# A change to a kernel

A Trainium2 kernel in raw Bass. Each change is traced through the code before it is run; then its result is given, and at the end why.

## The inputs

The reference program's inputs, by name, type and shape:

~~~text
x: float32 [128, 64, 128]
adj: float32 [64, 64]
L0_gnn_Wg0: float32 [128, 128]
L0_gnn_bg0: float32 [128]
L0_gnn_Wg1: float32 [128, 128]
L0_gnn_bg1: float32 [128]
L0_gnn_Wih: float32 [4, 512, 128]
L0_gnn_Whh: float32 [4, 512, 128]
L0_gnn_bih: float32 [4, 512]
L0_gnn_bhh: float32 [4, 512]
L0_ffn_router_w: float32 [32, 128]
L0_ffn_router_b: float32 [32]
L0_ffn_W1: float32 [32, 128, 32]
L0_ffn_b1: float32 [32, 32]
L0_ffn_W2: float32 [32, 32, 128]
L0_ffn_b2: float32 [32, 128]
L1_gnn_W1: float32 [128, 128]
L1_gnn_b1: float32 [128]
L1_gnn_W2: float32 [128, 128]
L1_gnn_b2: float32 [128]
L1_ffn_Wg: float32 [128, 8]
L1_ffn_bg: float32 [8]
L1_ffn_W1: float32 [8, 128, 512]
L1_ffn_b1: float32 [8, 512]
L1_ffn_W2: float32 [8, 512, 128]
L1_ffn_b2: float32 [8, 128]
~~~

## The kernel

This version passes the check below. Parts that the changes do not touch are left out, as marked.

~~~python
from contextlib import ExitStack
import concourse.bass as bass
from concourse import mybir
F32 = mybir.dt.float32
BF16 = mybir.dt.bfloat16
F32R = mybir.dt.float32r
I32 = mybir.dt.int32
ALU = mybir.AluOpType
ACT = mybir.ActivationFunctionType
AX = mybir.AxisListType
P = 128
D = 128
NODES = 64
BATCH = 128
TOK = BATCH * NODES
TILE = 512
NT = TOK // TILE
RING = 4
LAG = 3
GROUP = 4
SKIPS = 4
AFTER = 3
# ... lines 23 to 26 left out
EPS = 1e-5
SHIFTS = 24
BESIDE_LSTM = (5, 5, 4, 4)
BESIDE_FFN = ((2, 8),)
LEAF = 16
BIG = 2.0 ** 100
HALF_EXPONENT = float(0x1fbd1df5)
class Chain:
    def __init__(self, engine, sem):
        self.engine, self.sem, self.n = engine, sem, 0
    def made(self, ins):
        self.n += 1
        ins.then_inc(self.sem, 1)
        return self.n
    def wait(self, n):
        self.engine.wait_ge(self.sem, n)
    def __call__(self, ins):
        self.wait(self.made(ins))
    def restart(self):
        self.engine.sem_clear(self.sem)
        self.n = 0
def build(nc, xT, adj, adjT, wg, bg0, bg1, wihT, whhT, bih, bhh, rwT, rb, f0w1, f0b1, f0w2, f0b2,
          g1w, g1b1, g1b2, wgate, bgate, f1w1, f1b1, f1w2, f1b2, outT):
    with ExitStack() as ctx:
        def sb(name, shape, dt=F32):
            return ctx.enter_context(nc.sbuf_tensor(name, shape, dt))
        def sem(name):
            return ctx.enter_context(nc.semaphore(name))
        X = sb("X", [P, TOK])
        with ExitStack() as first:
            Hh, WL, W11, W21, W10, W20 = (first.enter_context(nc.sbuf_tensor(name, shape, F32)) for name, shape in (
                ("Hh", [P, TOK]),
                ("WL", [P, 2, SKIPS, 4, D]),
                ("W11", [P, E1, H1]), ("W21", [P, E1, C1, D]),
                ("W10", [P, C0, P]), ("W20", [P, C0, D])))
        W11H, W21H = sb("W11H", [P, E1, H1], F32R), sb("W21H", [P, E1, C1, D], F32R)
        W11L = sb("W11L", [P, E1, H1], F32R)
        NXH, NXL = sb("NXH", [P, GROUP, TILE], F32R), sb("NXL", [P, GROUP, TILE], F32R)
        HIDH, HIDL = sb("HIDH", [P, RING, TILE], F32R), sb("HIDL", [P, RING, TILE], F32R)
        W21L = sb("W21L", [P, E1, C1, D], F32R)
        WG = sb("WG", [P, 2, D])
        BG = sb("BG", [P, 2, D])
        WIH, WHH = WL[:, 0], WL[:, 1]
        BL = sb("BL", [P, 2, SKIPS, 4])
        RW = sb("RW", [P, E0])
        RB = sb("RB", [P, E0])
# ... lines 73 to 77 left out
        WGATE = sb("WGATE", [P, E1])
        BGATE = sb("BGATE", [P, E1])
# ... lines 80 to 92 left out
        MIX_A = sb("MIX_A", [P, P])
        MIX_U = sb("MIX_U", [P, P])
        MIX_UT = sb("MIX_UT", [P, P])
        CX = sb("CX", [P, GROUP, TILE])
        SQ = sb("SQ", [P, GROUP, TILE])
        RS = sb("RS", [P, GROUP, TILE])
        NX = sb("NX", [P, GROUP, TILE])
        PS = ctx.enter_context(nc.psum_tensor("PS", [P, 8, TILE], F32))
        LG = sb("LG", [P, GROUP * 4, E0])
# ... lines 102 to 104 left out
        RSTD = sb("RSTD", [P, GROUP * 4])
        OHT = RS[0:E0, :, :]
# ... lines 107 to 111 left out
        WB, PR = SQ[:, 0:2, :], SQ[:, 2:4, :]
        BLS = sb("BLS", [P, SKIPS, 4])
        GT = (CX, SQ)
        CC, TC, HS = RS[:, 0:2, :], RS[:, 2:4, :], NX[:, 0:2, :]
        bl_sum = sem("bl_sum")
        ld_adj, ld_x, ld_g, ld_w = sem("ld_adj"), sem("ld_x"), sem("ld_g"), sem("ld_w")
        ADJ = sb("ADJ", [NODES, NODES])
        ADJT = sb("ADJT", [NODES, NODES])
        mix_zero = sem("mix_zero")
        WLOADS = [
# ... lines 122 to 128 left out
        GLOADS = [(WG[:, :, :], wg), (BG[:, 0, :], bg0.partition_broadcast(P)), (BG[:, 1, :], bg1.partition_broadcast(P))]
        N_LOADS = len(WLOADS)
        G_LOADS = len(GLOADS) + 2
        QB = sb("QB", [P, NODES])
        YQ = sb("YQ", [NODES, 1])
        YB = sb("YB", [P, 1])
        QT = sb("QT", [NODES, NODES])
        sc = sb("sc", [P, 24])
        VC = sb("VC", [NODES, 4])
        ROW = sb("ROW", [P, NODES])
        OFF = sb("OFF", [P, NODES + 1])
        RSQ = sb("RSQ", [P, NODES])
        NE2 = sb("NE2", [P, 2, NODES])
        TMP = sb("TMP", [NODES, 2, NODES])
        HALF = NODES // 2
        CF = sb("CF", [P, 2, HALF])
        SCRATCH = sb("SCRATCH", [P, 15 * 3 * NODES])
        XB = SCRATCH[:, 0:HALF * SHIFTS].rearrange("p (i k) -> p i k", k=SHIFTS)
        GER = SCRATCH[:, HALF * SHIFTS:HALF * SHIFTS + 2 * NODES].rearrange("p (a b) -> p a b", a=2)
        STEPS0, STEPS1 = (SCRATCH[0:NODES, 1024 + 64 * k:1088 + 64 * k].rearrange("p (i a c) -> p i a c", a=2, c=2)
                          for k in range(2))
        TERMS = SCRATCH[0:NODES, 1152:1152 + 8 * LEAF].rearrange("p (c i a b) -> p c i a b", c=2, a=2, b=2)
        LAM = sb("LAM", [P, SHIFTS])
        REC = sb("REC", [P, SHIFTS])
        CNT = sb("CNT", [P, SHIFTS])
        ZZ = sb("ZZ", [NODES, 2, NODES])
        V6 = sb("V6", [NODES, 3, 2])
        AE = sb("AE", [NODES, 3])
        SC3 = sb("SC3", [NODES, 3, 3])
        lf = sb("lf", [NODES, 42, LEAF + 1])
        UU = sb("UU", [NODES, 2, NODES])
# ... lines 160 to 165 left out
        S = {}
        LN = "mean cent sq var sd rec spread norm "
# ... lines 168 to 173 left out
        L = {(p, n): sem(f"lstm{p}_{n}") for p in range(1, SKIPS + 1) for n in ("gate", "act", "fc", "ig", "c", "tc", "h")}
        stored = sem("stored")
        block = ctx.enter_context(nc.Block())
        def tok(t, n=TILE):
            return bass.ds(t * TILE, n)
        def plan(p):
            windows = NODES // p
            batches = {1: 8, 2: 16, 3: 16, 4: 32}[p]
            return windows, batches, BATCH // batches // 2
        BLOCK = 32
        def window(p, i, u, t):
            windows, batches, _ = plan(p)
            if p == 1:
                return Hh[:, bass.ds((i * 2 + u) * TILE, TILE)].rearrange("q (w b) -> q w b", b=batches)
            block, first = (i * 2 + u, 0) if batches == BLOCK else (i, u * batches)
            view = Hh[:, bass.ds(block * (BLOCK * NODES), BLOCK * NODES)].rearrange("q (n b) -> q n b", b=BLOCK)
            return view[:, t:t + (windows - 1) * p + 1:p, first:first + batches]
        def wide(x, p):
            windows, batches, _ = plan(p)
            return x[:, 0:windows * batches].rearrange("q (w b) -> q w b", b=batches)
        def by_batch(i, u):
            view = Hh[:, bass.ds(i * (BLOCK * NODES), BLOCK * NODES)].rearrange("q (n b) -> q b n", b=BLOCK)
            return view[:, u * (TILE // NODES):(u + 1) * (TILE // NODES), :]
        def batches_of(x):
            return x.rearrange("q (b n) -> q b n", n=NODES)
        GATES = (0, 2, 1, 3)
        def first_step(t):
            return 1 + 7 * t // 2
        def tiles_at(i, after):
            return [t for t in range(NT) if i - first_step(t) == after]
        assert first_step(NT - 1) + 7 <= NODES - 3
        @block.sync
        def _(sp):
            sp.dma_start(ADJ[:, :], adj).then_inc(ld_adj, 16)
            sp.dma_start(ADJT[:, :], adjT).then_inc(ld_adj, 16)
            for k in range(4):
                sp.dma_start(X[:, k * TOK // 4:(k + 1) * TOK // 4], xT[:, k * TOK // 4:(k + 1) * TOK // 4])\
                  .then_inc(ld_x, 16)
            for dst, src in GLOADS:
                sp.dma_start(dst, src).then_inc(ld_g, 16)
            sp.wait_ge(mix_zero, 1)
            for r in range(2):
                blk = slice(r * NODES, (r + 1) * NODES)
                sp.dma_start(MIX_A[blk, blk], adjT).then_inc(ld_g, 16)
            for dst, src in WLOADS:
                sp.dma_start(dst, src).then_inc(ld_w, 16)
            sp.wait_ge(mixes_ready, 1)
            for m, (mix, u) in enumerate(((MIX_U, 0), (MIX_UT, 1))):
                for r in range(2):
                    blk = slice(r * NODES, (r + 1) * NODES)
                    sp.dma_start(mix[blk, blk], UU[:, u, :]).then_inc(mixes_ready, 16)
            with sp.Fori(0, NT) as t:
                sp.wait_ge(S["f1", "out"], t + 1)
                sp.dma_start(outT[:, tok(t)], X[:, tok(t)]).then_inc(stored, 16)
            sp.wait_ge(stored, 16 * NT)
        @block.gpsimd
        def _(pool):
            g = nc.gpsimd
            ch = Chain(pool, adj_chain)
            g.memset(ident[:, :], 0.0)
            g.memset(ones[:, :], 1.0)
            g.memset(mean_w[:, :], 1.0 / D)
            g.memset(eps_c[:, 0:1], EPS)
            g.memset(eps_c[:, 1:2], 1e-30)
            ch(g.memset(MIX_A[:, :], 0.0))
            ch(g.affine_select(out=ident[:, :], in_=ident[:, :], compare_op=ALU.not_equal, fill=1.0, base=0,
                               pattern=[[-1, P]], channel_multiplier=1))
            g.drain().then_inc(consts, 1)
            g.nop().then_inc(mix_zero, 1)
            g.memset(ident_b[:, :], 0.0)
            g.memset(neg_sel[:, :, :], -BIG)
            g.memset(sel1[:, :, :, :], 1.0)
            g.memset(GW3[:, :, :, :], 0.0)
            g.iota(iota_e[:, :], [[1, E0]], base=-64, channel_multiplier=0, allow_small_or_imprecise_dtypes=True)
            g.iota(iota_k[:, :], [[1, SHIFTS]], base=1, channel_multiplier=0, allow_small_or_imprecise_dtypes=True)
            g.iota(iota_p[:, :], [[1, 1]], base=0, channel_multiplier=1, allow_small_or_imprecise_dtypes=True)
            g.memset(MIX_U[:, :], 0.0)
            ch(g.memset(MIX_UT[:, :], 0.0))
            g.affine_select(out=ident_b[:, :], in_=ident_b[:, :], compare_op=ALU.not_equal, fill=1.0, base=0,
                            pattern=[[-1, P]], channel_multiplier=1)
            ch(g.affine_select(out=neg_sel[:, :, :], in_=neg_sel[:, :, :], compare_op=ALU.is_ge, fill=0.0, base=0,
                               pattern=[[P, C0], [1, P]], channel_multiplier=-H0))
            ch(g.affine_select(out=neg_sel[:, :, :], in_=neg_sel[:, :, :], compare_op=ALU.is_gt, fill=0.0, base=H0,
                               pattern=[[-P, C0], [-1, P]], channel_multiplier=H0))
            for u in range(GROUP):
                ch(g.affine_select(out=sel1[:, u, :, :], in_=sel1[:, u, :, :], compare_op=ALU.is_ge, fill=0.0,
                                   base=-32 * u, pattern=[[-3, E1], [0, P]], channel_multiplier=1))
                ch(g.affine_select(out=sel1[:, u, :, :], in_=sel1[:, u, :, :], compare_op=ALU.is_gt, fill=0.0,
                                   base=32 * u + 3, pattern=[[3, E1], [0, P]], channel_multiplier=-1))
            g.drain().then_inc(consts, 1)
            pool.wait_ge(L[SKIPS, "h"], 2 + 2 * SKIPS * plan(SKIPS)[2])
            with pool.Fori(0, NT // GROUP) as i:
                for u in range(GROUP):
                    x = batches_of(X[:, tok(i * GROUP + u)])
                    g.tensor_tensor(x, x, by_batch(i, u), ALU.add).then_inc(S["f0", "res"], 1)
            with pool.Fori(0, NT // GROUP) as i:
                for u in range(GROUP):
                    pool.wait_ge(S["f0", "norm"], i * GROUP + u + 1)
                    g.tensor_copy(Hh[:, tok(i * GROUP + u)], NX[:, u, :]).then_inc(S["f0", "kept"], 1)
            g.nop().then_inc(S["f0", "room"], GROUP)
            with pool.Fori(0, NT // GROUP) as i:
                for u in range(GROUP):
                    t = i * GROUP + u
                    pool.wait_ge(S["f0", "relu"], i * GROUP + u + 1)
                    g.tensor_tensor(X[:, tok(t)], X[:, tok(t)], SQ[:, u, :], ALU.add).then_inc(S["f0", "room"], 1)
            pool.wait_ge(S["f0", "room"], GROUP + NT)
            g.nop().then_inc(S["f0", "out"], 1)
            for k, (w, high, low) in enumerate(((W11[:, :, :], W11H[:, :, :], W11L[:, :, :]),
                                                (W21[:, :, :, :], W21H[:, :, :, :], W21L[:, :, :, :]))):
                g.tensor_copy(high, w).then_inc(S["f1", "split"], 1)
                pool.wait_ge(S["f1", "split"], 2 * k + 1)
                g.tensor_tensor(low, w, high.bitcast(F32), ALU.subtract).then_inc(S["f1", "split"], 1)
        @block.vector
        def _(dve):
            v = nc.vector
            ch = Chain(dve, eig_v)
            dve.wait_ge(consts, 1)
            dve.wait_ge(ld_adj, 32)
            pe_n = [0]
            act_n = [0]
            def ask_pe(ins):
                pe_n[0] += 1
                ins.then_inc(eig_req, 1)
                dve.wait_ge(eig_pe, pe_n[0])
            def ask(ins):
                pe_n[0] += 1
                ins.then_inc(eig_req, 1)
            def root_twice(ins, x, out, tmp, step=None):
                act_n[0] += 1
                ins.then_inc(eig_sq, 1)
                if step is not None:
                    gnn_beside_root(step)
                dve.wait_ge(eig_act, act_n[0])
                ch(v.reciprocal(tmp, out))
                ch(v.scalar_tensor_tensor(out, tmp, x, out, ALU.mult, ALU.add))
            def blocks(x):
                return x.rearrange("p (q d) -> p q d", q=TILE // P)
            def row_bias(row):
                return row.unsqueeze(1).to_broadcast([P, TILE // P, D])
            def done(n, t):
                dve.wait_ge(S["g0", n], t + 1)
            def gnn_beside_row(step):
                if step == 0:
                    dve.wait_ge(ld_x, 64)
                    dve.wait_ge(ld_g, 16 * G_LOADS)
                for t in tiles_at(step, 1):
                    done("mean", t)
                    v.tensor_tensor(CX[:, t % 4, :], X[:, tok(t)], PS[:, 2, :], ALU.subtract).then_inc(S["g0", "cent"], 1)
                for t in tiles_at(step, 6):
                    done("y2", t)
                    v.tensor_tensor(blocks(SQ[:, t % 4, :]), blocks(PS[:, 6, :]), row_bias(BG[:, 1, :]), ALU.add)\
                     .then_inc(S["g0", "y2s"], 1)
                for t in tiles_at(step, 3):
                    done("sd", t)
                    cols = slice(4 * (t % 4), 4 * (t % 4) + 4)
                    v.reciprocal(RSTD[:, cols], RSTD[:, cols]).then_inc(S["g0", "rec"], 1)
            def gnn_beside_root(step):
                for t in tiles_at(step, 3):
                    done("rec", t)
                    done("y1", t)
                    for q in range(TILE // P):
                        last = v.scalar_tensor_tensor(SQ[:, t % 4, q * P:(q + 1) * P], PS[:, 4, q * P:(q + 1) * P],
                                                      RSTD[:, 4 * (t % 4) + q:4 * (t % 4) + q + 1], BG[:, 0, :],
                                                      ALU.mult, ALU.add)
                    last.then_inc(S["g0", "y1s"], 1)
            LOW, UP = slice(0, NODES), slice(NODES, P)
            def s(k):
                return sc[LOW, k:k + 1]
            def both(k):
                return sc[:, k:k + 1]
            def absolute(out, x):
                return v.scalar_tensor_tensor(out, x, -1.0, x, ALU.mult, ALU.max)
# ... lines 346 to 365 left out
            def lrow(k, a=0, b=LEAF):
                return lf[:, k, a:b]
            def one(k):
                return lf[:, k, 0:1]
# ... lines 370 to 398 left out
                def after(n):
                    yield
                    lc.wait(n)
# ... lines 402 to 525 left out
            DR, ER, EP = ROW[LOW, :], OFF[LOW, 1:], OFF[LOW, 0:NODES]
# ... lines 527 to 564 left out
                joint = st.made(v.scalar_tensor_tensor(XB[UP, HALF - 1, :], REC[UP, :], NE2[UP, 0, HALF:HALF + 1],
                                                       XB[UP, HALF - 1, :], ALU.mult, ALU.add))
                yield
                st.wait(joint)
                negative = st.made(v.tensor_scalar(XB, XB, 0.0, None, ALU.is_lt))
                yield
                st.wait(negative)
                counted = st.made(v.tensor_reduce(CNT[:, :], XB.rearrange("p i k -> p k i"), AX.X, ALU.add))
                yield
                st.wait(counted)
                moved = st.made(v.tensor_scalar(REC[LOW, :], CNT[UP, :], -1.0, None, ALU.mult))
                yield
                st.wait(moved)
                flagged = st.made(v.scalar_tensor_tensor(CNT[LOW, :], CNT[LOW, :], iota_p[:, 0:1], REC[LOW, :],
                                                         ALU.subtract, ALU.is_le))
                yield
                st.wait(flagged)
                place = st.made(v.tensor_reduce(s(4), CNT[LOW, :], AX.X, ALU.add))
                yield
                st.wait(place)
                st(v.scalar_tensor_tensor(s(2), s(4), s(3), s(2), ALU.mult, ALU.add))
                st(v.tensor_scalar(s(3), s(3), 1.0 / (SHIFTS + 1), None, ALU.mult))
                st(v.tensor_copy(sc[UP, 2:4], sc[LOW, 2:4]))
            def bisect_and_sweep(passes, sweeps):
                with dve.Fori(0, passes):
                    st = Chain(dve, sturm_v)
                    lc = Chain(dve, leaf_v)
                    st.restart()
                    lc.restart()
                    counting = halves(st)
                    def sturm_step():
                        next(counting, None)
                    for _ in leaf_sweeps(lc, sweeps):
                        sturm_step()
                    for _ in counting:
                        pass
            def at(st, n, g, u=0, per=1):
                dve.wait_ge(S[st, n], g * (GROUP * per) + u + 1)
            def centre(st, g):
                for u in range(GROUP):
                    at(st, "mean", g, u)
                    v.tensor_tensor(CX[:, u, :], X[:, tok(g * GROUP + u)], PS[:, u, :], ALU.subtract)\
                     .then_inc(S[st, "cent"], 1)
            def normalise(st, g):
                dve.wait_ge(S[st, "sd"], g + 1)
                v.reciprocal(RSTD[:, :], RSTD[:, :]).then_inc(S[st, "rec"], 1)
                for u in range(GROUP):
                    at(st, "spread", g, u)
                    v.tensor_tensor(NX[:, u, :], CX[:, u, :], PS[:, 4 + u, :], ALU.mult).then_inc(S[st, "norm"], 1)
            dve.wait_ge(ld_w, 16 * N_LOADS)
            v.tensor_tensor(BLS[:, :, :], BL[:, 0, :, :], BL[:, 1, :, :], ALU.add).then_inc(bl_sum, 1)
            def passes_beside_lstm():
                st = Chain(dve, sturm_v)
                lc = Chain(dve, leaf_v)
                for sweeps in BESIDE_LSTM:
                    counting = halves(st)
                    for _ in leaf_sweeps(lc, sweeps):
                        next(counting, None)
                        yield
                    for _ in counting:
                        yield
            eigenvalues = passes_beside_lstm()
            def beside_lstm(pieces):
                for _ in range(pieces):
                    next(eigenvalues, None)
            for p in range(1, SKIPS + 1):
                windows, batches, pairs = plan(p)
                cols = windows * batches
                v.nop().then_inc(L[p, "h"], 2)
                for i in range(pairs):
                    for t in range(p):
                        pieces = 3 if t == 0 else 7 if p == 3 else 10
                        for u in range(2):
                            n = i * (2 * p) + (2 * t + u)
                            gate = lambda k: GT[u][:, k, 0:cols]
                            c, tc = CC[:, u, 0:cols], TC[:, u, 0:cols]
                            beside_lstm(pieces)
                            dve.wait_ge(L[p, "act"], n + 3)
                            if t == 0:
                                v.tensor_tensor(c, gate(0), gate(2), ALU.mult).then_inc(L[p, "c"], 1)
                            else:
                                v.tensor_tensor(c, c, gate(1), ALU.mult).then_inc(L[p, "fc"], 1)
                                v.tensor_tensor(gate(0), gate(0), gate(2), ALU.mult).then_inc(L[p, "fc"], 1)
                                dve.wait_ge(L[p, "fc"], i * (4 * (p - 1)) + 4 * (t - 1) + 2 * u + 2)
                                v.tensor_tensor(c, c, gate(0), ALU.add).then_inc(L[p, "c"], 1)
                        for u in range(2):
                            n = i * (2 * p) + (2 * t + u)
                            beside_lstm(pieces)
                            dve.wait_ge(L[p, "tc"], n + 1)
                            h = window(p, i, u, p - 1) if t == p - 1 else wide(HS[:, u, :], p)
                            v.tensor_tensor(h, wide(GT[u][:, 3, :], p), wide(TC[:, u, :], p), ALU.mult)\
                             .then_inc(L[p, "h"], 1)
            for _ in eigenvalues:
                pass
            def first_of(eq, one, width, peak, source, small):
                iota = iota_e[:, 0:width].unsqueeze(1).to_broadcast([P, GROUP * 4, width])
                def spread(x):
                    return x.unsqueeze(2).to_broadcast([P, GROUP * 4, width])
                small(v.tensor_reduce(M16[:, peak, :], source, AX.X, ALU.max))
                small(v.tensor_tensor(eq, source, spread(M16[:, peak, :]), ALU.is_ge))
                small(v.tensor_tensor(eq, eq, iota, ALU.mult))
                small(v.tensor_reduce(M16[:, 5, :], eq, AX.X, ALU.min))
                small(v.tensor_tensor(one, spread(M16[:, 5, :]), iota, ALU.is_equal))
            dve.wait_ge(L[SKIPS, "h"], 2 + 2 * SKIPS * plan(SKIPS)[2])
            def inverse(g):
                dve.wait_ge(S["f0", "sd"], g + 1)
                v.reciprocal(RSTD[:, :], RSTD[:, :]).then_inc(S["f0", "rec"], 1)
            def logits(g):
                for u in range(GROUP):
                    at("f0", "spread", g, u)
                    v.tensor_tensor(NX[:, u, :], CX[:, u, :], PS[:, 4 + u, :], ALU.mult).then_inc(S["f0", "norm"], 1)
                dve.wait_ge(S["f0", "lg"], g + 1)
                v.tensor_tensor(LG[:, :, :], PS[:, 4, :].rearrange("p (b e) -> p b e", e=E0),
                                RB[:, :].unsqueeze(1).to_broadcast([P, GROUP * 4, E0]), ALU.add)\
                 .then_inc(S["f0", "lgs"], 1)
            def choice(g):
                dve.wait_ge(S["f0", "lgs"], g + 1)
                first_of(EQ0[:, :, :], ONE0[:, :, :], E0, 0, LG[:, :, :], Chain(dve, S["f0", "small"]))
                v.nop().then_inc(S["f0", "oh"], 1)
            centre("f0", 0)
            inverse(0)
            with dve.Fori(0, NT // GROUP - 1) as g:
                dve.sem_clear(S["f0", "small"])
                logits(g)
                centre("f0", g + 1)
                choice(g)
                inverse(g + 1)
                dve.wait_ge(S["f0", "kept"], g * GROUP + GROUP)
            dve.sem_clear(S["f0", "small"])
            logits(NT // GROUP - 1)
            choice(NT // GROUP - 1)
            dve.wait_ge(S["f0", "kept"], NT)
            for passes, sweeps in BESIDE_FFN:
                bisect_and_sweep(passes, sweeps)
            lam = s(17)
            ch(v.tensor_scalar(s(5), s(3), (SHIFTS + 1) / 2.0, None, ALU.mult))
            ch(v.tensor_tensor(lam, s(2), s(5), ALU.add))
# ... lines 702 to 707 left out
            CUTS = slice(LEAF - 1, 3 * LEAF, LEAF)
            BELOW = slice(LEAF, 3 * LEAF + 1, LEAF)
            def three(k, per=1):
                return SCRATCH[LOW, k * 3 * NODES:(k + per) * 3 * NODES].rearrange("p (m j) -> p m j", m=3)
            D3, E3, P3, NE3, QQ, RR = three(0), three(1), three(2), three(3, 2), three(5, 2), three(7, 2)
            GM, EQ, CD, CU, ZD, ZU = (three(k) for k in range(9, 15))
# ... lines 714 to 736 left out
            def ends(t, i):
                return t[:, :, i:2 * NODES - i:last - 2 * i]
# ... lines 739 to 776 left out
            def cut(c, torn, sign, live):
                ch(v.tensor_scalar(s(6), ER[:, c:c + 1], 0.0, 0.5, ALU.is_ge, ALU.subtract))
                ch(v.tensor_scalar(s(6), s(6), 2.0, None, ALU.mult))
                ch(v.scalar_tensor_tensor(s(7), ZD[:, 0, c + 1:c + 2], s(6), ZD[:, 0, c:c + 1], ALU.mult, ALU.add))
                ch(v.tensor_scalar(sign, s(7), 0.0, 0.5, ALU.is_lt, ALU.subtract))
                ch(absolute(ZU[:, 0, 0:2], ZD[:, torn, c:c + 2]))
                ch(v.tensor_reduce(s(7), ZU[:, 0, 0:2], AX.X, ALU.max))
                ch(v.tensor_tensor(s(7), s(7), ER[:, c:c + 1], ALU.mult))
                ch(absolute(s(7), s(7)))
                ch(v.tensor_tensor(live, s(7), s(18), ALU.is_gt))
# ... lines 787 to 793 left out
            def choose(out, a, b, flag):
                ch(v.tensor_tensor(s(2), a, b, ALU.subtract))
                ch(v.scalar_tensor_tensor(out, s(2), flag, b, ALU.mult, ALU.add))
# ... lines 797 to 806 left out
            dve.wait_ge(S["f0", "out"], 1)
            with dve.Fori(0, NT // GROUP) as g:
                centre("g1", g)
                normalise("g1", g)
# ... lines 811 to 826 left out
            def spread(x):
                return x.unsqueeze(2).to_broadcast([P, GROUP * 4, E1])
            def by_tile(x):
                return x.rearrange("p (u q) e -> p u q e", u=GROUP)
            def part(k):
                return GW3[:, :, :, k:3 * E1:3].rearrange("p q u e -> p u q e")
            GATE = (
# ... lines 834 to 848 left out
            DEVIATION = (
# ... lines 850 to 858 left out
            WEIGHTS = (
# ... lines 860 to 902 left out
                if k == 95:
                    v.tensor_copy(part(2), by_tile(rest)).then_inc(S["f1", "w3"], 1)
                if k == CHUNKS - C1:
                    dve.wait_ge(S["f1", "wT"], n + 1)
                    v.tensor_copy(WT3[:, :], PS[:, 3, :]).then_inc(S["f1", "wTs"], 1)
            CHUNKS = GROUP * E1 * C1
            def main(g, n):
                for k in range(CHUNKS + LAG):
                    if k < CHUNKS:
                        at("f1", "act", g, k, E1 * C1)
                        v.tensor_tensor(HIDL[:, k % RING, :], NX[:, k % RING, :], HIDH[:, k % RING, :].bitcast(F32),
                                        ALU.subtract).then_inc(S["f1", "low"], 1)
                    ke = (k - LAG) // C1
                    if k >= LAG and (k - LAG) % C1 == C1 - 1:
                        u, e = ke // E1, ke % E1
                        at("f1", "used", g, ke * C1 + C1 - 1, E1 * C1)
                        at("f1", "wbs", g, ke, E1)
                        v.scalar_tensor_tensor(PR[:, e % 2, :], PS[:, 6 + e % 2, :], B21[:, e:e + 1], WB[:, e % 2, :],
                                               ALU.add, ALU.mult).then_inc(S["f1", "prod"], 1)
                        at("f1", "prod", g, ke + 2, E1)
                        last = v.tensor_tensor(X[:, tok(g * GROUP + u)], X[:, tok(g * GROUP + u)], PR[:, e % 2, :], ALU.add)
                        if e == E1 - 1:
                            last.then_inc(S["f1", "out"], 1)
                    if n is not None:
                        prepare(k, n)
            dve.wait_ge(S["g1", "out"], NT)
            dve.wait_ge(S["f1", "split"], 4)
            v.nop().then_inc(S["f1", "prod"], 2)
            for k in range(CHUNKS + 2):
                prepare(k, 0, (3, 4, 5, 6))
            with dve.Fori(0, NT // GROUP - 1) as g:
                main(g, g + 1)
            main(NT // GROUP - 1, None)
        @block.scalar
        def _(act):
            a = nc.scalar.activation
            for n in range(1 + NODES - 2):
                act.wait_ge(eig_sq, n + 1)
                x, out = (sc[0:NODES, 3:4], sc[0:NODES, 4:5]) if n == 0 else (sc[:, 8:9], sc[:, 9:10])
                a(out, x, ACT.Sqrt, bias=eps_c[0:NODES if n == 0 else P, 1:2]).then_inc(eig_act, 1)
                for t in tiles_at(n - 1, 7):
                    act.wait_ge(S["g0", "m2"], t + 1)
                    a(by_batch(t // GROUP, t % GROUP), batches_of(PS[:, 7, :]), ACT.Relu).then_inc(S["g0", "out"], 1)
                for t in tiles_at(n - 1, 4):
                    act.wait_ge(S["g0", "m1"], t + 1)
                    a(RS[:, t % 4, :], PS[:, 5, :], ACT.Relu).then_inc(S["g0", "g"], 1)
                for t in tiles_at(n - 1, 1):
                    act.wait_ge(S["g0", "cent"], t + 1)
                    a(SQ[:, t % 4, :], CX[:, t % 4, :], ACT.Square).then_inc(S["g0", "sq"], 1)
                for t in tiles_at(n - 1, 2):
                    act.wait_ge(S["g0", "var"], t + 1)
                    a(RSTD[:, 4 * (t % 4):4 * (t % 4) + 4], PS[:, 2, 0:4], ACT.Sqrt, bias=eps_c[:, 0:1])\
                        .then_inc(S["g0", "sd"], 1)
            def at(st, n, g, u=0, per=1):
                act.wait_ge(S[st, n], g * (GROUP * per) + u + 1)
            def squares(st, g):
                for u in range(GROUP):
                    at(st, "cent", g, u)
                    a(SQ[:, u, :], CX[:, u, :], ACT.Square).then_inc(S[st, "sq"], 1)
            def deviations(st, g):
                at(st, "var", g, GROUP - 1)
                a(RSTD[:, :], PS[:, 4, 0:GROUP * 4], ACT.Sqrt, bias=eps_c[:, 0:1]).then_inc(S[st, "sd"], 1)
            act.wait_ge(bl_sum, 1)
            a(warm[:, :], eps_c[:, 0:1], ACT.Sigmoid)
            for p in range(1, SKIPS + 1):
                windows, batches, pairs = plan(p)
                cols = windows * batches
                if p > 1:
                    act.wait_ge(L[p - 1, "h"], 2 + 2 * (p - 1) * plan(p - 1)[2])
                nc.scalar.nop().then_inc(L[p, "act"], 2)
                with act.Fori(0, pairs) as i:
                    for t in range(p):
                        for u in range(2):
                            n = i * (2 * p) + (2 * t + u)
                            act.wait_ge(L[p, "h"], n + 1)
                            for m, k in enumerate(GATES):
                                if k == 1 and t == 0:
                                    continue
                                per = i * (2 * (4 * p - 1)) + ((0 if t == 0 else 6 + 8 * (t - 1)) + u * (3 if t == 0 else 4))
                                act.wait_ge(L[p, "gate"], per + (m + 1 if t or m < 2 else m))
                                last = a(GT[u][:, k, 0:cols], PS[:, 4 * u + k, 0:cols], ACT.Tanh if k == 2 else ACT.Sigmoid,
                                         bias=BLS[:, p - 1, k:k + 1])
                            last.then_inc(L[p, "act"], 1)
                        for u in range(2):
                            n = i * (2 * p) + (2 * t + u)
                            act.wait_ge(L[p, "c"], n + 1)
                            a(TC[:, u, 0:cols], CC[:, u, 0:cols], ACT.Tanh).then_inc(L[p, "tc"], 1)
            a(warm[:, :], eps_c[:, 0:1], ACT.Sqrt)
            def statistics(g):
                squares("f0", g)
                at("f0", "var", g, GROUP - 1)
                a(RSTD[:, :], PS[:, 0, 0:GROUP * 4], ACT.Sqrt, bias=eps_c[:, 0:1]).then_inc(S["f0", "sd"], 1)
            def flags(g):
                for u in range(GROUP):
                    at("f0", "ohT", g, u)
                    a(NOT0[:, tok(g * GROUP + u)], PS[0:E0, 4 + u, :], ACT.Copy, scale=-1.0, bias=1.0)\
                        .then_inc(S["f0", "nots"], 1)
            statistics(0)
            with act.Fori(0, NT // GROUP - 1) as g:
                statistics(g + 1)
                flags(g)
            flags(NT // GROUP - 1)
            nc.scalar.nop().then_inc(S["f0", "bank"], GROUP)
            act.wait_ge(S["f0", "nots"], NT)
            with act.Fori(0, NT // GROUP) as g:
                for u in range(GROUP):
                    a(OHT[:, u, :], NOT0[:, tok(g * GROUP + u)], ACT.Copy, scale=-1.0, bias=1.0)\
                        .then_inc(S["f0", "flags"], 1)
                for k in range(GROUP * C0 + AFTER):
                    if k < GROUP * C0:
                        at("f0", "hid", g, k, C0)
                        if k >= 4:
                            at("f0", "o", g, k - 4, C0)
                        a(CX[:, k % 4, :], PS[:, k % 4, :], ACT.Relu, bias=B10[:, k % C0:k % C0 + 1])\
                            .then_inc(S["f0", "act"], 1)
                    if k >= C0 + AFTER - 1 and (k - AFTER + 1) % C0 == 0:
                        u = (k - AFTER + 1) // C0 - 1
                        at("f0", "fin", g, u)
                        at("f0", "room", g, u)
                        a(SQ[:, u, :], PS[:, 4 + u, :], ACT.Relu).then_inc(S["f0", "relu"], 1)
                        at("f0", "relu", g, u)
                        nc.scalar.nop().then_inc(S["f0", "bank"], 1)
            with act.Fori(0, NT // GROUP) as g:
                squares("g1", g)
                deviations("g1", g)
                for u in range(GROUP):
                    at("g1", "m1", g, u)
                    a(RS[:, u, :], PS[:, 4 + u, :], ACT.Relu, bias=G1B1[:, 0:1]).then_inc(S["g1", "g"], 1)
            CHUNKS = GROUP * E1 * C1
            def prepare(k, n, banks=(3, 3, 3, 3)):
                for u in range(GROUP):
                    if k == 11 * u + 2:
                        at("f1", "cent", n, u)
                        a(RS[:, u, :], CX[:, u, :], ACT.Square).then_inc(S["f1", "sq"], 1)
                    if k == 11 * u + 6:
                        at("f1", "var", n, u)
                        a(RSTD[:, 4 * u:4 * u + 4], PS[:, banks[u], 0:4], ACT.Copy).then_inc(S["f1", "vars"], 1)
# ... lines 1040 to 1061 left out
            for k in range(CHUNKS + 1):
                prepare(k, 0, (3, 4, 5, 6))
            with act.Fori(0, NT // GROUP - 1) as g:
                main(g, g + 1)
            main(NT // GROUP - 1, None)
        @block.tensor
        def _(pe):
# ... lines 1069 to 1072 left out
            def asked():
                requests[0] += 1
                pe.wait_ge(eig_req, requests[0])
            def variance(out, squares):
                for q in range(TILE // P):
                    last = mm(out[:, q:q + 1], squares[:, q * P:(q + 1) * P], mean_w[:, 0:1], start=True, stop=True)
                return last
            def spread(out, u):
                for q in range(TILE // P):
                    b = 4 * u + q
                    last = mm(out[:, q * P:(q + 1) * P], RSTD[:, b:b + 1].broadcast_to([P, P]), ident[:, :],
                              start=True, stop=True)
                return last
            def used(n, t):
                if t:
                    pe.wait_ge(S["g0", n], t)
            def made(n, t):
                pe.wait_ge(S["g0", n], t + 1)
            def by_blocks(bank, src, weight, t, n):
                for q in range(TILE // P):
                    last = mm(PS[:, bank, q * P:(q + 1) * P], src[:, t % 4, q * P:(q + 1) * P], weight, start=True, stop=True)
                last.then_inc(S["g0", n], 1)
            def gnn_after_row(step):
                for t in tiles_at(step, 6):
                    made("y2s", t)
                    used("out", t)
                    by_blocks(7, SQ, MIX_A[:, :], t, "m2")
                for t in tiles_at(step, 5):
                    made("g", t)
                    used("y2s", t)
                    by_blocks(6, RS, WG[:, 1, :], t, "y2")
                for t in tiles_at(step, 0):
                    used("sd", t)
                    mm(PS[:, 2, :], mean_w[:, :], X[:, tok(t)], start=True, stop=True).then_inc(S["g0", "mean"], 1)
                for t in tiles_at(step, 2):
                    used("y1s", t)
                    by_blocks(4, CX, WG[:, 0, :], t, "y1")
                    made("sq", t)
                    variance(PS[:, 2, 0:4], SQ[:, t % 4, :]).then_inc(S["g0", "var"], 1)
                for t in tiles_at(step, 3):
                    made("y1s", t)
                    used("g", t)
                    by_blocks(5, SQ, MIX_A[:, :], t, "m1")
            asked()
            mm(PS[0:NODES, 0, 0:NODES], ones[0:NODES, 0:NODES], TMP[:, 1, :], start=True, stop=True).then_inc(eig_pe, 1)
            for i in range(NODES):
                asked()
                mm(PS[:, 0, i:NODES], YQ[:, 0:1].broadcast_to([NODES, P]), QB[0:NODES, i:], start=True, stop=True)\
                    .then_inc(eig_pe, 1)
                if i == 0:
                    pe.wait_ge(ld_x, 64)
                    pe.wait_ge(ld_g, 16 * G_LOADS)
                if i < NODES - 2:
                    gnn_after_row(i)
                if i == NODES - 2:
                    mm(PS[0:NODES, 1, 0:NODES], QB[0:NODES, :], I64, start=True, stop=True)
            def at(st, n, g, u=0, per=1):
                pe.wait_ge(S[st, n], g * (GROUP * per) + u + 1)
            def moments(st, g):
                for u in range(GROUP):
                    mm(PS[:, u, :], mean_w[:, :], X[:, tok(g * GROUP + u)], start=True, stop=True)\
                        .then_inc(S[st, "mean"], 1)
                for u in range(GROUP):
                    at(st, "sq", g, u)
                    variance(PS[:, 4, 4 * u:4 * u + 4], SQ[:, u, :]).then_inc(S[st, "var"], 1)
                pe.wait_ge(S[st, "rec"], g + 1)
                for u in range(GROUP):
                    spread(PS[:, 4 + u, :], u).then_inc(S[st, "spread"], 1)
            def by_tokens(st, g, src, ready, weight, bank, made):
                for u in range(GROUP):
                    at(st, ready, g, u)
                    for q in range(TILE // P):
                        last = mm(PS[:, bank + u, q * P:(q + 1) * P], src[:, u, q * P:(q + 1) * P], weight,
                                  start=True, stop=True)
                    last.then_inc(S[st, made], 1)
            def gnn(st, weights, mixes):
                with pe.Fori(0, NT // GROUP) as g:
                    moments(st, g)
                    by_tokens(st, g, NX, "norm", weights[:, 0, :], 0, "y1")
                    pe.wait_ge(mixes_ready, 1 + 4 * 16)
                    by_tokens(st, g, SQ, "y1s", mixes[0][:, :], 4, "m1")
                    by_tokens(st, g, RS, "g", weights[:, 1, :], 0, "y2")
                    by_tokens(st, g, SQ, "y2s", mixes[1][:, :], 4, "m2")
                    at(st, "out", g, GROUP - 1)
            pe.wait_ge(rows_read, 1)
            pe.wait_ge(S["g0", "out"], NT)
            pe.wait_ge(ld_w, 16 * N_LOADS)
            for p in range(1, SKIPS + 1):
                windows, batches, pairs = plan(p)
                if p > 1:
                    pe.wait_ge(L[p - 1, "h"], 2 + 2 * (p - 1) * plan(p - 1)[2])
                with pe.Fori(0, pairs) as i:
                    for t in range(p):
                        for u in range(2):
                            n = i * (2 * p) + (2 * t + u)
                            gates = [k for k in GATES if t or k != 1]
                            pe.wait_ge(L[p, "act"], n + 1)
                            for k in gates:
                                ins = mm(wide(PS[:, 4 * u + k, :], p), WIH[:, p - 1, k, :], window(p, i, u, t),
                                         start=True, stop=(t == 0))
                                if t == 0:
                                    ins.then_inc(L[p, "gate"], 1)
                            if t:
                                pe.wait_ge(L[p, "h"], n + 1)
                                for k in gates:
                                    mm(wide(PS[:, 4 * u + k, :], p), WHH[:, p - 1, k, :], wide(HS[:, u, :], p),
                                       start=False, stop=True).then_inc(L[p, "gate"], 1)
            pe.wait_ge(L[SKIPS, "h"], 2 + 2 * SKIPS * plan(SKIPS)[2])
            def statistics(g):
                pe.wait_ge(S["f0", "res"], g * GROUP + GROUP)
                for u in range(GROUP):
                    mm(PS[:, u, :], mean_w[:, :], X[:, tok(g * GROUP + u)], start=True, stop=True)\
                        .then_inc(S["f0", "mean"], 1)
                for u in range(GROUP):
                    at("f0", "sq", g, u)
                    variance(PS[:, 0, 4 * u:4 * u + 4], SQ[:, u, :]).then_inc(S["f0", "var"], 1)
            def logits(g):
                pe.wait_ge(S["f0", "rec"], g + 1)
                for u in range(GROUP):
                    spread(PS[:, 4 + u, :], u).then_inc(S["f0", "spread"], 1)
                for u in range(GROUP):
                    at("f0", "norm", g, u)
                    for q in range(TILE // P):
                        b = 4 * u + q
                        last = mm(PS[:, 4, b * E0:(b + 1) * E0], NX[:, u, q * P:(q + 1) * P], RW[:, :],
                                  start=True, stop=True)
                last.then_inc(S["f0", "lg"], 1)
            def flags(g):
                pe.wait_ge(S["f0", "oh"], g + 1)
                for u in range(GROUP):
                    for q in range(TILE // P):
                        last = mm(PS[0:E0, 4 + u, q * P:(q + 1) * P], ONE0[:, 4 * u + q, :], ident[:, :],
                                  start=True, stop=True)
                    last.then_inc(S["f0", "ohT"], 1)
                pe.wait_ge(S["f0", "nots"], g * GROUP + GROUP)
            statistics(0)
            with pe.Fori(0, NT // GROUP - 1) as g:
                logits(g)
                statistics(g + 1)
                flags(g)
            logits(NT // GROUP - 1)
            flags(NT // GROUP - 1)
            pe.wait_ge(S["f0", "kept"], NT)
            def experts(g):
                LAG = 2
                for k in range(GROUP * C0 + LAG):
                    if k < GROUP * C0:
                        u, c = k // C0, k % C0
                        if k >= 4:
                            at("f0", "act", g, k - 4, C0)
                        mm(PS[:, k % 4, :], W10[:, c, :], Hh[:, tok(g * GROUP + u)], start=True, stop=False)
                        mm(PS[:, k % 4, :], neg_sel[:, c, :], NOT0[:, tok(g * GROUP + u)], start=False, stop=True)\
                            .then_inc(S["f0", "hid"], 1)
                    if k >= LAG:
                        j = k - LAG
                        u, c = j // C0, j % C0
                        if c == 0:
                            at("f0", "bank", g, u)
                        at("f0", "act", g, j, C0)
                        mm(PS[:, 4 + u, :], W20[:, c, :], CX[:, j % 4, :], start=(c == 0), stop=False)\
                            .then_inc(S["f0", "o"], 1)
                        if c == C0 - 1:
                            at("f0", "flags", g, u)
                            mm(PS[:, 4 + u, :], B20[:, :], OHT[:, u, :], start=False, stop=True)\
                                .then_inc(S["f0", "fin"], 1)
            with pe.Fori(0, NT // GROUP - 1) as g:
                experts(g)
            asked()
# ... lines 1241 to 1252 left out
            CHUNKS = GROUP * E1 * C1
            def product(out, wh, wl, xh, xl, start, stop):
                mm(out, wh, xh, start=start, stop=False)
                mm(out, wl, xh, start=False, stop=False)
                return mm(out, wh, xl, start=False, stop=stop)
# ... lines 1258 to 1315 left out
            for k in range(CHUNKS):
                prepare(k, 0, (3, 4, 5, 6))
            with pe.Fori(0, NT // GROUP - 1) as g:
                main(g, g + 1)
            main(NT // GROUP - 1, None)
def kernel(x, adj, L0_gnn_Wg0, L0_gnn_bg0, L0_gnn_Wg1, L0_gnn_bg1, L0_gnn_Wih, L0_gnn_Whh, L0_gnn_bih, L0_gnn_bhh,
           L0_ffn_router_w, L0_ffn_router_b, L0_ffn_W1, L0_ffn_b1, L0_ffn_W2, L0_ffn_b2, L1_gnn_W1, L1_gnn_b1,
           L1_gnn_W2, L1_gnn_b2, L1_ffn_Wg, L1_ffn_bg, L1_ffn_W1, L1_ffn_b1, L1_ffn_W2, L1_ffn_b2):
    import numpy as np
    import concourse.bacc as bacc
    from concourse.bass_utils import run_bass_kernel_spmd
    def n(a):
        return np.asarray(a)
    def lstm_w(w):
        return n(w).transpose(2, 0, 1).reshape(D, SKIPS, 4, D)
    def lstm_b(b):
        return n(b).reshape(SKIPS, 4, D).transpose(2, 0, 1)
    arrays = dict(
        xT=n(x).reshape(TOK, D).T, adj=n(adj), adjT=n(adj).T,
# ... lines 1335 to 1347 left out
    args = [nc.dram_tensor(k, a.shape, mybir.dt.from_np(a.dtype), kind="ExternalInput").ap()
            for k, a in arrays.items()]
    args.append(nc.dram_tensor("outT", (D, TOK), F32, kind="ExternalOutput").ap())
# ... lines 1351 to 1354 left out
~~~

## The check

Each version is built for the chip and then run in the instruction-level simulator with its race detector on. The run must end, and the outputs must be finite and agree with the reference within bounds. A version can fail by a data race, a semaphore race, a deadlock, NaN or inf, wrong values, a read of memory that it has not written, or a refusal by the build. The simulator fills memory that was never written with NaN and refuses most reads of bytes that still belong to an earlier tile.

## Change 1, to the kernel above

~~~diff
--- before.py
+++ after.py
@@ -261,8 +261,9 @@
                 ch(g.affine_select(out=sel1[:, u, :, :], in_=sel1[:, u, :, :], compare_op=ALU.is_gt, fill=0.0,
                                    base=32 * u + 3, pattern=[[3, E1], [0, P]], channel_multiplier=-1))
             g.drain().then_inc(consts, 1)
-            pool.wait_ge(L[SKIPS, "h"], 2 + 2 * SKIPS * plan(SKIPS)[2])
-            with pool.Fori(0, NT // GROUP) as i:
+            halves_of = NT // GROUP // plan(SKIPS)[2]
+            for i in range(NT // GROUP):
+                pool.wait_ge(L[SKIPS, "h"], 2 + 2 * SKIPS * (i // halves_of + 1))
                 for u in range(GROUP):
                     x = batches_of(X[:, tok(i * GROUP + u)])
                     g.tensor_tensor(x, x, by_batch(i, u), ALU.add).then_inc(S["f0", "res"], 1)
@@ -968,7 +969,7 @@
                 windows, batches, pairs = plan(p)
                 cols = windows * batches
                 if p > 1:
-                    act.wait_ge(L[p - 1, "h"], 2 + 2 * (p - 1) * plan(p - 1)[2])
+                    act.wait_ge(L[p - 1, "act"], 2 + 2 * (p - 1) * plan(p - 1)[2])
                 nc.scalar.nop().then_inc(L[p, "act"], 2)
                 with act.Fori(0, pairs) as i:
                     for t in range(p):
@@ -1159,9 +1160,10 @@
             pe.wait_ge(ld_w, 16 * N_LOADS)
             for p in range(1, SKIPS + 1):
                 windows, batches, pairs = plan(p)
-                if p > 1:
-                    pe.wait_ge(L[p - 1, "h"], 2 + 2 * (p - 1) * plan(p - 1)[2])
                 with pe.Fori(0, pairs) as i:
+                    if p > 1:
+                        before = 2 * (p - 1) * plan(p - 1)[2] // pairs
+                        pe.wait_ge(L[p - 1, "h"], i * before + (before + 2))
                     for t in range(p):
                         for u in range(2):
                             n = i * (2 * p) + (2 * t + u)
~~~

### Trace

1. Hunks in order.
   - Pool: the residual add becomes an unrolled loop over i, with `halves_of` and a staged wait on `L[SKIPS, "h"]`. It touches X, Hh and `S["f0","res"]`.
   - ACT: the wait at the head of each LSTM stage moves from `L[p-1,"h"]` to `L[p-1,"act"]`, before the nop that adds 2 to `L[p,"act"]`. It touches CX/SQ (as GT), RS (as TC) and the PSUM banks.
   - PE: one wait for the full `L[p-1,"h"]` becomes a wait per pair. It touches Hh and PSUM banks 0-7.

2. Sizes. `plan` gives (windows, batches, pairs) of (64,8,8), (32,16,4), (21,16,4), (16,32,2). The final h counts are 18, 18, 26, 18. NT // GROUP = 4, so `halves_of` = 2.

3. Pool. The waits are 10, 10, 18, 18. Can i=1 read block 1 too early? For p=4, `window` uses block `i*2+u`, so pair 0 writes blocks 0 and 1. It brings h to 2+8 = 10. Pair 1 owns blocks 2 and 3 and ends at 18. `by_batch(i, u)` reads block i only. X still has this one writer here, and PE waits for `res`. It closes on the counts.

4. PE Hh reads.
   - p=2: before = 2*1*8//4 = 4, so the waits are 6, 10, 14, 18. At 6, p=1 pairs 0 and 1 have written 512-column tiles 0-3, which is block 0, and p=2 pair 0 reads block 0.
   - p=3: before = 4, waits 6 to 18, block i to block i.
   - p=4: before = 12, waits 14 and 26. At 14, p=3 blocks 0 and 1 are done, exactly what pair 0 reads.
   
   The last value equals each total, so there is no deadlock, and the data dependence holds.

5. PSUM. May PE overwrite a bank that ACT is still reading from stage p-1? PE waits `L[p,"act"] >= n+1`. The first 2 come from ACT's nop, behind `act.wait_ge(L[p - 1, "act"], ...)`. For p=2 that is 2+16 = 18, the completion of the last gate activation. That closes the banks. HS is safe too, because those activations followed PE's last reads of HS.

6. GT. Stage p writes `GT[u][:, k, 0:cols]` from ACT. The last reader in stage p-1 is DVE's `v.tensor_tensor(h, wide(GT[u][:, 3, :], p), wide(TC[:, u, :], p), ALU.mult)`. What orders that read before ACT's new write? Take p=1 to p=2. ACT's last gate activation, n=15, needed h >= 16, so it covers 14 multiplies. The final two, n=14 and n=15, remain. The new ACT wait counts ACT's own work and covers neither.

7. ACT's next wait is `act.wait_ge(L[p, "h"], n + 1)`: 1 for u=0, 2 for u=1. Both are met by DVE's `v.nop().then_inc(L[p, "h"], 2)`. That nop directly follows the issue of the n=15 multiply, with no `dve.wait_ge(L[p-1,"h"], ...)` between. The Trainium skill's PSUM page states that a nop runs on the sequencer, which waits only for earlier instructions to be dispatched, and its increment is no completion signal. So h of stage 2 can reach 2 while the n=15 multiply is reading SQ[:,3,:] and TC[:,1,:].

8. Does the `gate` wait supply the missing order? PE's first p=2 matmuls now require `L[1,"h"] >= 6`, not 18, and `L[2,"act"]`, which comes from ACT. Neither includes h 17 or 18. ACT at n=1 then writes GT[1][:,3,0:512], the same SQ bytes that the n=15 multiply reads. The n=0 write of CX[:,3,:] lacks a printed closing line against the n=14 multiply, though left-out waits in `leaf_sweeps` or `halves` might cover that one. Nothing stands between the n=15 multiply and the nop. Before the change, ACT's wait for `L[p-1,"h"]` = 18 ordered both.

9. TC. ACT's tanh into TC waits for `L[p,"c"]`, raised by a stage-p DVE instruction queued behind the multiply on a strict FIFO engine. This waits on a datapath completion, unlike the nop, so TC is not the weak point. The same GT gap recurs at p=2 to 3, where PE needs h >= 6 of 18, and at 3 to 4, 14 of 26.

10. Ranking. Counts, blocks, banks and the pool wait agree. The fault is the write-after-read on GT at each stage boundary, ordered only by a DVE nop. In time the multiply may well finish first, since several activations precede the GT[1] gate-3 write, so values would probably stay right. A detector that follows semaphore order should still report CX/SQ as unordered between DVE and ACT. The forecast is a data race; the remaining doubt is whether the detector grants the nop engine order.

Verdict before the run: it fails with a data race (chance of passing: 22 in 100).

### Result

The version failed with a data race.

~~~text
RaceCondition: Single-core race (core 0)
WRITE(SQ) without proper synchronization with prior op READ(SQ) which is DVE instruction #1809, but this WRITE is only synchronized with DVE instructions through #1807.
Prior Instruction I-3034 : DVE TensorTensor wait:S[lstm1_tc]>=16 out=[dt.float32@Hh_set+7680:[[8192, 128], [1, 512]]] in=[dt.float32@SQ_set+1536:[[2048, 128], [1, 512]], dt.float32@RS_set+1536:[[2048, 128], [1, 512]]] op=AluOpType.mult  update:S[lstm1_h]++1
Current Instruction I-9199 : ACT Activation wait:S[lstm2_gate]>=R[Activation_tmp_9196] out=[dt.float32@SQ_set+1536:[[2048, 128], [1, 512]]] in=[dt.float32@PS_set+3584:[[4096, 128], [1, 512]], dt.float32@BLS_set+7:[[16, 128], [1, 1]], 1, 0] func=ActivationFunctionType.Sigmoid  update:S[lstm2_act]++1
~~~

## Trying a fix

Steps 6 to 8 found it. I-3034, waiting for `lstm1_tc` >= 16, is the n=15 multiply, DVE #1809; I-9199 overwrites SQ+1536 covered only through #1807. The DVE nop that opens each stage must follow the completed multiplies, so the new wait goes there, for every p > 1.

~~~diff
--- before.py
+++ after.py
@@ -632,4 +632,6 @@
                 windows, batches, pairs = plan(p)
                 cols = windows * batches
+                if p > 1:
+                    dve.wait_ge(L[p - 1, "h"], 2 + 2 * (p - 1) * plan(p - 1)[2])
                 v.nop().then_inc(L[p, "h"], 2)
                 for i in range(pairs):
~~~

ACT's first gate activation of stage p needs `L[p, "h"]` >= 1, which only the nop supplies, now after 18, 18 or 26 in the previous stage. That orders CX, SQ and RS. DVE waits only for its own issued work, so no cycle arises, and PE's early matmuls and the pool's staged adds stay. The remaining risk is a hidden race in the PE or pool hunks, whose printed counts and blocks agree. Chance of passing: 88 in 100.

The patched version passed the check.

The run confirms the wait before the nop, and with it the PE and pool hunks as they stand together; no run tested either hunk alone, and the patched version was not run on a chip. The patch cures the fault. It gives up the overlap of ACT's first gate activations with the last multiplies; PE's early matmuls stay. Another place was an ACT wait between its nop and its first gate activation.

## Why change 1 failed

Before the change, ACT's wait for the full `L[p - 1, "h"]` meant that every multiply of the earlier stage had completed. The deciding rule is in the Trainium skill's PSUM page: a sequencer nop's increment is no completion signal. The order is therefore missing on a chip too. Five activations precede the reported write, so whether data would really be spoiled is unclear; not run.

The trace in hindsight. The forecast was right and so was the cause. Steps 6 to 8 decided it and hold. The result settles step 10's doubt: the checker does not treat the nop as completion of the multiply ahead of it. Step 8 left the n=14 pair on `CX` open because of left-out lines, and the message does not name it. The gaps of step 9 at stages 2 to 3 and 3 to 4 are also not named. The patched version has none of these, since its DVE wait stands before each nop with p > 1. Step 10's remark on timing was a guess, not run.

To carry over. When a wait between stages is swapped for the waiting engine's own counter, list the other engines' last reads and writes of each reused buffer and find a completion count covering them. A credit raised by a nop behind those accesses does not count as one, unless the nop's engine has first waited for their completion, as in the patched version, or made them complete with an explicit drain.
